# A change to a kernel

A Trainium2 kernel in raw Bass for eight cores. Each change is traced through the code before it is run; then its result is given, and at the end why.

## The inputs

From the reference program:

~~~python
kernel_name = 'mk_sandwich_d1_jaxref_1024_8fa582'
~~~

The reference program's inputs, by name, type and shape, before any split over the cores:

~~~text
L0_attn_x: float32 [8, 4096, 1024]
L0_ffn_slot_init: float32 [64, 1024]
L0_ffn_w1: float32 [2048, 512]
L0_ffn_b1: float32 [512]
L0_ffn_w2: float32 [512, 64]
L0_ffn_b2: float32 [64]
L0_ffn_tau: float32 [1]
L0_ffn_Wih: float32 [3072, 1024]
L0_ffn_Whh: float32 [3072, 1024]
L0_ffn_bih: float32 [3072]
L0_ffn_bhh: float32 [3072]
L0_ffn_wq: float32 [1024, 256]
L0_ffn_bq: float32 [256]
L0_ffn_wk: float32 [1024, 256]
L0_ffn_bk: float32 [256]
L0_ffn_wv: float32 [1024, 1024]
L0_ffn_bv: float32 [1024]
L0_ffn_ln_g: float32 [1024]
L0_ffn_ln_b: float32 [1024]
L0_ffn_wvp: float32 [1024, 1024]
L0_ffn_bvp: float32 [1024]
L0_ffn_wo: float32 [1024, 1024]
L0_ffn_bo: float32 [1024]
~~~

## The kernel

This version passes the check below.

~~~python
import numpy as np
import ml_dtypes
import concourse.bass as bass
import concourse.mybir as mybir
from concourse.bass_utils import run_bass_kernel_spmd
from contextlib import ExitStack
F32 = mybir.dt.float32
BF16 = mybir.dt.bfloat16
AF = mybir.ActivationFunctionType
OP = mybir.AluOpType
AX = mybir.AxisListType.X
P = 128
NT = 32
NP = NT // 2
D = 1024
H = 512
NS = 64
DQ = 256
EPS = 1e-5
NCORES = 8
NX1 = 5
NX3 = 8
GC = 4
NW = 2
NMID = 4
NSL = NW + NMID
NCHUNK = 52
NG = NCHUNK // GC
ROWS = ("bhr", "bhz", "bhn", "bir", "biz", "bin", "bv", "bvp", "g", "b", "bo")
NROW = 2 * len(ROWS)
SELECT = {"r": ("bhr", "bir"), "z": ("bhz", "biz"), "hn": ("bhn",), "in": ("bin",), "bv": ("bv",),
          "bvp": ("bvp",), "g": ("g",), "b": ("b",), "bo0": 0, "bo1": 1}
NSEL = len(SELECT)
BY_TILE = ("stats", "make_x1", "cumsum", "sq_c", "scale2", "make_x2", "sq_x", "make_x3", "trans",
           "evac_t", "slot_in")
ORDER = [
    ("hidden_b", -2), ("top", -3), ("sq_x", -1), ("stats", 6), ("sq_c", 1), ("shift", -3),
    ("make_x2", 0), ("trans", -2), ("hidden_a", -2), ("exps", -3), ("weigh", -3), ("scale2", 1),
    ("sq_x", 0), ("cumsum", 2), ("make_x3", -1), ("slot_in", -8), ("slot_in", -7), ("make_x1", 3),
    ("make_x2", 1), ("gelu_b", -2), ("evac_t", -2), ("make_x3", 0), ("gelu_a", -2), ("stats", 7),
    ("sq_c", 2), ("scale2", 2), ("trans", -1), ("logits", -2), ("cumsum", 3), ("evac_t", -1),
    ("make_x1", 4),
]
class Lane:
    def __init__(self, sem):
        self.sem = sem
        self.count = 0
        self.ops = []
        self.reached = {}
    def _need(self, need):
        out = []
        for tok in need:
            if tok is None:
                continue
            sem, val = tok
            if self.reached.get(id(sem), 0) < val:
                self.reached[id(sem)] = val
                out.append(tok)
        return out
    def put(self, fn, *need):
        w = self._need(need)
        self.count += 1
        self.ops.append((w, fn, self.sem, 1))
        return (self.sem, self.count)
    def quiet(self, fn, *need):
        self.ops.append((self._need(need), fn, None, 0))
    def dma(self, sem, fn, *need):
        self.ops.append((self._need(need), fn, sem, 16))
        return (sem, 16)
    def wait(self, *need):
        self.ops.append((self._need(need), None, None, 0))
    def play(self, eng):
        for waits, fn, sem, inc in self.ops:
            for s, v in waits:
                eng.wait_ge(s, v)
            if fn is None:
                continue
            ins = fn(eng)
            if sem is not None:
                ins.then_inc(sem, inc)
def _build():
    nc = bass.Bass("TRN2", target_bir_lowering=False)
    def din(name, shp, dt=F32):
        return nc.dram_tensor(name, shp, dt, kind="ExternalInput").ap()
    x_d = din("x", [NT * P, D])
    out_d = nc.dram_tensor("out", [NT * P, D], F32, kind="ExternalOutput").ap()
    w1a_d = din("w1a", [P, 8 * H])
    w1b_d = din("w1b", [P, 8 * H])
    w2_d = din("w2", [P, 4 * NS])
    b1_d = din("b1", [H])
    b2_d = din("b2", [NS])
    tau_d = din("tau", [1])
    st_d = din("slotT", [P, 8 * NS])
    spk_d = din("slotP", [P, H])
    whh_d = din("whh", [3, P, 8 * D])
    wmid_d = din("wmid", [NG, P, GC * D])
    rows_d = din("rows", [NROW, H])
    bqk_d = din("bqk", [P, 4])
    wbf_d = nc.dram_tensor("wbf", [NG, P, GC * D], BF16, kind="Internal").ap()
    cmat_d = din("c_mat", [P, 4 * P], BF16)
    ce2_d = din("c_e2", [P, NT])
    cps_d = din("c_ps", [P, P])
    csel_d = din("c_sel", [NS, NSEL * P], BF16)
    x_r = x_d.rearrange("(j p) c -> p j c", p=P)
    out_r = out_d.rearrange("(j p) c -> p j c", p=P)
    def row(ap, n, parts):
        return ap.rearrange("(o j) -> o j", o=1).broadcast_to((parts, n))
    es = ExitStack()
    with es:
        sbt = lambda name, shp, dt=F32: es.enter_context(nc.sbuf_tensor(name, shp, dt))
        nsem = [0]
        def sem(name):
            nsem[0] += 1
            return es.enter_context(nc.semaphore(f"{name}_{nsem[0]}"))
        PE, DV, AC, PO = (Lane(sem(n)) for n in ("pe", "dv", "ac", "po"))
        SP = Lane(None)
        sb_x = sbt("sb_x", [P, NT * D])
        cmat = sbt("cmat", [P, 4 * P], BF16)
        c_e2 = sbt("ce2", [P, NT])
        alpha = sbt("alpha", [P, NT * NS], BF16)
        gh = sbt("gh", [P, 3 * H])
        sT = sbt("sT", [P, 8 * NS], BF16)
        w2 = sbt("w2_s", [P, 4 * NS], BF16)
        b2b = sbt("b2b", [P, NS])
        mv = sbt("mv", [P, NT * 2])
        nm = sbt("nm", [P, NT])
        r1 = sbt("r1", [P, NT])
        sq = sbt("sqs", [P, NT])
        s2 = sq
        vr = sbt("vr", [P, NT])
        r3 = vr
        half = sbt("half", [P, 4])
        tmp = sbt("tmp", [P, 8])
        smT = sbt("smT", [P, 8], BF16)
        smf = sbt("smf", [P, 8])
        crow = sbt("crow", [P, H], BF16)
        brow = sbt("brow", [NS, H], BF16)
        csel = sbt("csel", [NS, NSEL * P], BF16)
        tau = sbt("tau_s", [P, 1])
        itau = sbt("itau", [P, 1])
        bn6 = sbt("bn6", [P, 24])
        wsl = sbt("wsl", [P, NW * GC * D], BF16)
        tri, upr, one, eye = (cmat[:, k * P:(k + 1) * P] for k in range(4))
        R0 = es.enter_context(nc.psum_tensor("R0", [P, D], F32))
        R1 = es.enter_context(nc.psum_tensor("R1", [P, D], F32))
        R2 = es.enter_context(nc.psum_tensor("R2", [P, D], F32))
        R3 = es.enter_context(nc.psum_tensor("R3", [P, D], F32))
        RR = [R0, R1, R2, R3]
        SI = R2[:, 0:H]
        XB = R2[:, H:D].bitcast(BF16)
        BA = R3[:, 0:H]
        BB = R3[:, H:D]
        ea = ExitStack()
        sba = lambda name, shp, dt=F32: ea.enter_context(nc.sbuf_tensor(name, shp, dt))
        x1b = sba("x1b", [P, NX1 * D], BF16)
        w1a = sba("w1a_s", [P, 8 * H], BF16)
        junk = sba("junk", [P, D], BF16)
        xT = sba("xT", [P, 8 * 2 * P], BF16)
        htb = sba("htb", [P, 4 * 2 * P], BF16)
        x3b = sba("x3b_s", [P, NX3 * D], BF16)
        Lb = sba("Lb", [P, 2 * 4 * NS])
        db = sba("db", [P, 4 * NS])
        eb = db
        m8 = sba("m8", [P, 2 * 32])
        zb = sba("zb", [P, 4])
        rz = sba("rz", [P, 4])
        w1b = x3b[:, 4 * D:4 * D + 8 * H]
        rowf = x3b[0:NS, 3 * D:4 * D].bitcast(F32)
        b1r = Lb[0:NS, 0:H]
        xtail = sb_x[:, 24 * D:32 * D].bitcast(BF16)
        whh_at = (xtail[:, 0:8 * D], xtail[:, 8 * D:16 * D], wsl[:])
        def xs(j):
            return sb_x[:, j * D:(j + 1) * D]
        def x1s(j):
            return x1b[:, (j % NX1) * D:(j % NX1 + 1) * D]
        def x3s(j):
            return x3b[:, (j % NX3) * D:(j % NX3 + 1) * D]
        xTv = xT[:].rearrange("p (c t k) -> p c t k", t=2, k=P)
        kc = SP.dma(sem("c"), lambda s: s.dma_start(out=cmat[:], in_=cmat_d))
        xin = {}
        def load_x(a, n, *need):
            k = SP.dma(sem("x"), lambda s: s.dma_start(
                out=sb_x[:, a * D:(a + n) * D].rearrange("p (j c) -> p j c", c=D),
                in_=x_r[:, a:a + n, :]), *need)
            for j in range(a, a + n):
                xin[j] = k
        def gdma(name, out, in_, *need):
            return PO.dma(sem(name), lambda g: g.dma_start(out=out, in_=in_), *need)
        kst = gdma("st", sT[:], st_d)
        krz0 = PO.put(lambda g: g.memset(rowf, 0.0))
        khalf = PO.put(lambda g: g.memset(half[:], -0.5))
        kcz = PO.put(lambda g: g.memset(crow[:], 0.0))
        kbz = PO.put(lambda g: g.memset(brow[:], 0.0))
        load_x(0, 2)
        ke2 = SP.dma(sem("e2"), lambda s: s.dma_start(out=c_e2[:], in_=ce2_d))
        ktau = SP.dma(sem("tau"), lambda s: s.dma_start(out=tau[:], in_=row(tau_d, 1, P)))
        kb1 = SP.dma(sem("b1"), lambda s: s.dma_start(out=b1r, in_=row(b1_d, H, NS)))
        kb2 = SP.dma(sem("b2"), lambda s: s.dma_start(out=b2b[:], in_=row(b2_d, NS, P)))
        load_x(2, 2)
        krow = [SP.dma(sem("rows"), lambda s, o=o: s.dma_start(out=rowf[o:o + NROW, :], in_=rows_d), krz0)
                for o in (0, 32)]
        ksel = SP.dma(sem("sel"), lambda s: s.dma_start(out=csel[:], in_=csel_d))
        for a in range(4, 24, 2):
            load_x(a, 2)
        kw1a = gdma("w1a", w1a[:], w1a_d, xin[0])
        kw1b = gdma("w1b", w1b, w1b_d)
        kw2 = gdma("w2", w2[:], w2_d)
        kwh = {}
        t = DV.put(lambda v: v.tensor_reduce(smf[:], sT[:].rearrange("p (c s) -> p c s", s=NS),
                                             axis=AX, op=OP.add), kst)
        ksm = DV.put(lambda v: v.tensor_scalar(smT[:], smf[:], 1.0 / NS, None, op0=OP.mult), t)
        kst1, kr1, kx1, kC, kq, ks2, kx2, kv, kr3, kx3 = ({} for _ in range(10))
        kT, kxT, khA, khB, kgA, kgB, kL, kLe, kmx, kd, ke, kal, ksi, kag = ({} for _ in range(14))
        tt = {}
        def stats(j):
            b = bn6[:, (j % 2) * 12:(j % 2) * 12 + 12]
            DV.put(lambda v: v.bn_stats(b[:, 0:6], sb_x[:, j * D:j * D + H]), xin[j])
            t = DV.put(lambda v: v.bn_stats(b[:, 6:12], sb_x[:, j * D + H:(j + 1) * D]))
            kag[j] = DV.put(lambda v: v.bn_aggr(mv[:, 2 * j:2 * j + 2], b), t)
            n = 2 if j in (1, 3) else 4 if j > 3 and j % 4 == 3 else 0
            if not n:
                return
            a = j - n + 1
            mvp = mv[:, 2 * a:2 * j + 2].rearrange("p (t k) -> p t k", k=2)
            kn = DV.put(lambda v: v.tensor_scalar(nm[:, a:j + 1], mvp[:, :, 0], -1.0, None, op0=OP.mult), kag[j])
            t = PO.put(lambda g: g.tensor_scalar(r1[:, a:j + 1], mvp[:, :, 1], EPS, 1.0,
                                                 op0=OP.add, op1=OP.mult), kag[j])
            kr = PO.put(lambda g: g.tensor_tensor(r1[:, a:j + 1], r1[:, a:j + 1], half[:, 0:n],
                                                  op=OP.pow), t, khalf)
            for q in range(a, j + 1):
                kst1[q], kr1[q] = kn, kr
        def make_x1(j):
            kx1[j] = PO.put(lambda g: g.tensor_scalar(x1s(j), xs(j), nm[:, j:j + 1], r1[:, j:j + 1],
                                                      op0=OP.add, op1=OP.mult),
                            kr1[j], kst1[j], kC.get(j - NX1 + 2))
        def cumsum(j):
            R = RR[j % 2]
            first = j < 2
            if j >= 2:
                for h in range(2):
                    PE.quiet(lambda e, h=h: e.matmul(R[:, h * H:(h + 1) * H], upr, x1s(j - 2)[:, h * H:(h + 1) * H],
                                                     start=False, stop=False, skip_group_check=True),
                             kx1[j - 2], kx2[j - 2], kq[j - 2])
            if j >= 1:
                for h in range(2):
                    PE.quiet(lambda e, h=h: e.matmul(R[:, h * H:(h + 1) * H], one, x1s(j - 1)[:, h * H:(h + 1) * H],
                                                     start=(j == 1), stop=False, skip_group_check=True),
                             kx1[j - 1], kc)
            PE.quiet(lambda e: e.matmul(R[:, 0:H], tri, x1s(j)[:, 0:H], start=(j == 0), stop=True,
                                        skip_group_check=True), kx1[j], kc)
            kC[j] = PE.put(lambda e: e.matmul(R[:, H:D], tri, x1s(j)[:, H:D], start=(j == 0), stop=True,
                                              skip_group_check=True))
        def sq_c(j):
            kq[j] = AC.put(lambda a: a.activation(junk[:], RR[j % 2][:], AF.Square, scale=1.0 / 32.0,
                                                  accum_out=sq[:, j:j + 1]), kC[j], tt.get("junk"))
            tt["junk"] = kq[j]
        def scale2(j):
            t = PO.put(lambda g: g.tensor_tensor(s2[:, j:j + 1], sq[:, j:j + 1], c_e2[:, j:j + 1], op=OP.add),
                       kq[j], ke2)
            ks2[j] = PO.put(lambda g: g.tensor_tensor(s2[:, j:j + 1], s2[:, j:j + 1], half[:, 0:1], op=OP.pow), t)
        def make_x2(j):
            kx2[j] = DV.put(lambda v: v.scalar_tensor_tensor(xs(j), RR[j % 2][:], s2[:, j:j + 1], xs(j),
                                                             op0=OP.mult, op1=OP.add), ks2[j], kx1[j])
        def sq_x(j):
            kv[j] = AC.put(lambda a: a.activation(junk[:], xs(j), AF.Square, bias=nm[:, j:j + 1],
                                                  accum_out=vr[:, j:j + 1]), kx2[j], tt.get("junk"))
            tt["junk"] = kv[j]
        def make_x3(j):
            t = PO.put(lambda g: g.tensor_scalar(r3[:, j:j + 1], vr[:, j:j + 1], 1.0 / D, EPS,
                                                 op0=OP.mult, op1=OP.add), kv[j])
            t = PO.put(lambda g: g.tensor_tensor(r3[:, j:j + 1], r3[:, j:j + 1], half[:, 0:1], op=OP.pow), t)
            kx3[j] = PO.put(lambda g: g.tensor_scalar(x3s(j), xs(j), nm[:, j:j + 1], r3[:, j:j + 1],
                                                      op0=OP.add, op1=OP.mult),
                            t, kx2[j], ksi.get(j - NX3), kT.get(j - NX3), kc0 if 4 <= j < NX3 else None,
                            *(kbr if j == 3 else ()))
        def trans(j):
            for dc in range(8):
                fn = lambda e, dc=dc: e.transpose(XB[:, dc * P:(dc + 1) * P],
                                                  x3s(j)[:, dc * P:(dc + 1) * P], eye)
                if dc < 7:
                    PE.quiet(fn, kx3[j], kxT.get(j - 1))
                else:
                    kT[j] = PE.put(fn)
        def evac_t(j):
            kxT[j] = DV.put(lambda v: v.tensor_copy(xTv[:, :, j % 2, :],
                                                    XB.rearrange("p (c k) -> p c k", k=P)),
                            kT[j], khA.get(j // 2 - 1), khB.get(j // 2 - 1))
        def hidden(i, bank, jcs, out, *need):
            for q, jc in enumerate(jcs):
                ob = bank[:, q * 2 * P:(q + 1) * 2 * P]
                for dc in range(8):
                    PE.quiet(lambda e, jc=jc, dc=dc, ob=ob, q=q: e.matmul(
                        ob, w1a[:, dc * H + jc * P:dc * H + (jc + 1) * P],
                        xT[:, dc * 2 * P:(dc + 1) * 2 * P], start=(q == 0 and dc == 0), stop=False,
                        skip_group_check=True), kxT[2 * i], kxT[2 * i + 1], kw1a, *need)
                out[i] = PE.put(lambda e, jc=jc, ob=ob: e.matmul(
                    ob, crow[:, jc * P:(jc + 1) * P], one.unsqueeze(1).broadcast_to((P, 2, P)),
                    start=False, stop=True, skip_group_check=True), *kcr)
        def hidden_a(i):
            hidden(i, BA, (0, 1), khA, kLe.get(i - 1))
        def hidden_b(i):
            hidden(i, BB, (2, 3), khB, kgB.get(i - 1), tt.get("ghB"))
        def gelu_a(i):
            kgA[i] = AC.put(lambda a: a.activation(htb[:, 0:H], BA, AF.Gelu), khA[i], kL.get(i - 1))
        def gelu_b(i):
            kgB[i] = AC.put(lambda a: a.activation(htb[:, H:D], BB, AF.Gelu), khB[i], kL.get(i - 1))
        def logits(i):
            for t2 in range(2):
                for jc in range(4):
                    fn = lambda e, t2=t2, jc=jc: e.matmul(
                        BA[:, t2 * NS:(t2 + 1) * NS], htb[:, jc * 2 * P + t2 * P:jc * 2 * P + (t2 + 1) * P],
                        w2[:, jc * NS:(jc + 1) * NS], start=(t2 == 0 and jc == 0), stop=(jc == 3),
                        skip_group_check=True)
                    if t2 == 1 and jc == 3:
                        kL[i] = PE.put(fn)
                    else:
                        PE.quiet(fn, kgA[i], kgB[i], kw2)
        def Lg(k):
            return Lb[:, (k % 2) * 4 * NS:(k % 2 + 1) * 4 * NS]
        def m8g(k, r):
            v = m8[:, (k % 2) * 32:(k % 2 + 1) * 32].rearrange("p (t k) -> p t k", k=8)
            return v[:, :, r:r + 1].broadcast_to((P, 4, NS))
        def by4(ap):
            return ap.rearrange("p (t s) -> p t s", s=NS)
        def top(i):
            k, o = i // 2, (i % 2) * 2 * NS
            lo = Lg(k)[:, o:o + 2 * NS]
            kLe[i] = DV.put(lambda v: v.tensor_tensor(
                lo.rearrange("p (t s) -> p t s", s=NS), BA[:, 0:2 * NS].rearrange("p (t s) -> p t s", s=NS),
                b2b[:].unsqueeze(1).broadcast_to((P, 2, NS)), op=OP.add), kL[i], kb2, kal.get(4 * k - 5))
            for t2 in range(2):
                q = (k % 2) * 32 + (i % 2) * 16 + 8 * t2
                kmx[i] = DV.put(lambda v, t2=t2, q=q: v.max(out=m8[:, q:q + 8], in_=lo[:, t2 * NS:(t2 + 1) * NS]),
                                kLe[i])
        def shift(i):
            if i % 2:
                k = i // 2
                kd[k] = DV.put(lambda v: v.tensor_tensor(by4(db[:]), by4(Lg(k)), m8g(k, 0), op=OP.subtract),
                               kmx[i], ke.get(k - 1))
        def exps(i):
            if i % 2:
                k = i // 2
                AC.quiet(lambda a: a.preload_act_table(AF.Exp))
                ke[k] = AC.put(lambda a: a.activation(eb[:], db[:], AF.Exp, scale=itau[:]), kd[k], kit,
                               kal.get(4 * k - 1))
                if k < NT // 4 - 1:
                    AC.quiet(lambda a: a.preload_act_table(AF.Gelu))
        def weigh(i):
            if i % 2:
                k = i // 2
                m = DV.put(lambda v: v.tensor_tensor(by4(Lg(k)), by4(Lg(k)), m8g(k, 7), op=OP.is_ge), kd[k])
                t = DV.put(lambda v: v.tensor_tensor(eb[:], eb[:], Lg(k), op=OP.mult), ke[k], m)
                t = DV.put(lambda v: v.tensor_reduce(zb[:], by4(eb[:]), axis=AX, op=OP.add), t)
                t = DV.put(lambda v: v.reciprocal(rz[:], zb[:]), t)
                t = DV.put(lambda v: v.tensor_tensor(
                    by4(alpha[:, 4 * k * NS:4 * (k + 1) * NS]), by4(eb[:]),
                    rz[:].unsqueeze(2).broadcast_to((P, 4, NS)), op=OP.mult), t)
                for q in range(4 * k, 4 * k + 4):
                    kal[q] = t
        def slot_in(j):
            for dc in range(8):
                fn = lambda e, dc=dc: e.matmul(SI[:, dc * NS:(dc + 1) * NS], x3s(j)[:, dc * P:(dc + 1) * P],
                                               alpha[:, j * NS:(j + 1) * NS], start=(j == 0 and dc == 0),
                                               stop=(j == NT - 1), skip_group_check=True)
                if dc < 7:
                    PE.quiet(fn, kal[j], kx3[j])
                else:
                    ksi[j] = PE.put(fn)
        kgh = {}
        def add_rows(out, what, first=True, *need):
            k = list(SELECT).index(what)
            return PE.put(lambda e: e.matmul(out, csel[:, k * P:(k + 1) * P], brow[:], start=first, stop=False,
                                             skip_group_check=True), ksel, *kbr, *need)
        def gate_h(g, bank, *need):
            add_rows(bank, ("r", "z", "hn")[g], True, *need)
            for dc in range(8):
                for h in range(2):
                    fn = lambda e, dc=dc, h=h: e.matmul(
                        bank[h * NS:(h + 1) * NS, :], sT[:, dc * NS:(dc + 1) * NS],
                        whh_at[g][:, dc * D + h * H:dc * D + (h + 1) * H], start=False, stop=(dc == 7),
                        skip_group_check=True)
                    if dc == 7 and h == 1:
                        t = PE.put(fn)
                    else:
                        PE.quiet(fn, kwh[g], kst, *need)
            kgh[g] = AC.put(lambda a: a.activation(gh[:, g * H:(g + 1) * H], bank, AF.Identity), t)
            return t
        def const_sum():
            for dc in range(8):
                fn = lambda e, dc=dc: e.matmul(
                    SI[0:NS, :], smT[:, dc:dc + 1].broadcast_to((P, NS)), w1b[:, dc * H:(dc + 1) * H],
                    start=(dc == 0), stop=(dc == 7))
                if dc < 7:
                    PE.quiet(fn, kw1b, ksm)
            return PE.put(fn)
        def const_row():
            t = DV.put(lambda v: v.tensor_tensor(b1r, SI[0:NS, :], b1r, op=OP.add), kc0, kb1)
            a = DV.put(lambda v: v.tensor_copy(crow[0:1, :], b1r[0:1, :]), t, kcz)
            h = DV.put(lambda v: v.tensor_copy(htb[32:33, 0:H], b1r[32:33, :]), t)
            b = DV.put(lambda v: v.tensor_tensor(crow[32:33, :], b1r[32:33, :], htb[32:33, 0:H], op=OP.subtract),
                       h, kcz)
            return a, b
        def bias_rows():
            a = DV.put(lambda v: v.tensor_copy(brow[0:32, :], rowf[0:32, :]), kbz, *krow)
            h = DV.put(lambda v: v.tensor_copy(htb[32:64, H:D], rowf[32:64, :]), *krow)
            b = DV.put(lambda v: v.tensor_tensor(brow[32:64, :], rowf[32:64, :], htb[32:64, H:D], op=OP.subtract),
                       h, kbz)
            return a, b
        def tau_row():
            t = DV.put(lambda v: v.tensor_reduce(tmp[:, 0:1], tau[:], axis=AX, op=OP.max,
                                                 apply_absolute_value=True), ktau)
            t = DV.put(lambda v: v.tensor_scalar(tmp[:, 1:2], tmp[:, 0:1], 0.1, None, op0=OP.add), t)
            return DV.put(lambda v: v.reciprocal(itau[:], tmp[:, 1:2]), t)
        AC.quiet(lambda a: a.preload_act_table(AF.Gelu))
        STAGE = dict(stats=stats, make_x1=make_x1, cumsum=cumsum, sq_c=sq_c, scale2=scale2, make_x2=make_x2,
                     sq_x=sq_x, make_x3=make_x3, trans=trans, evac_t=evac_t, slot_in=slot_in, hidden_a=hidden_a,
                     hidden_b=hidden_b, gelu_a=gelu_a, gelu_b=gelu_b, logits=logits, top=top, shift=shift,
                     exps=exps, weigh=weigh)
        WHH_AT = {1: 0, 3: 1, 5: 2}
        GATE_AT = {5: 0, 8: 1, 11: 2}
        CAST_AT = {8: (2,), 9: (3,), 10: (4,), 11: (5,), 12: (7, 9), 13: (11,), 14: (6,)}
        def slot(g):
            w = g % NSL
            return (wsl[:, w * GC * D:(w + 1) * GC * D] if w < NW else
                    msl[:, (w - NW) * GC * D:(w - NW + 1) * GC * D])
        DN = R1[:, 0:NS]
        def weight_sum(tiles):
            for j in tiles:
                t = PE.put(lambda e, j=j: e.matmul(DN, one, alpha[:, j * NS:(j + 1) * NS], start=(j == 0),
                                                   stop=(j == NT - 1), skip_group_check=True), kal[j], kx2[NT - 1])
            return t
        tw = {}
        kcast = {}
        for i in range(-4, NP + 6):
            if i in GATE_AT:
                g = GATE_AT[i]
                t = gate_h(g, BB, kgB[i - 3])
                tt["ghB"] = kgh[g]
                if g < 2:
                    load_x(24 + 4 * g, 2, t)
                    load_x(26 + 4 * g, 2, t)
                else:
                    tt["slots"] = t
            if i == 1:
                kbr = bias_rows()
                kit = tau_row()
            if i == 2:
                kc0 = const_sum()
                kcr = const_row()
            if i in WHH_AT:
                g = WHH_AT[i]
                kwh[g] = gdma("whh", whh_at[g], whh_d[g], *((kc0,) if g == 2 else ()))
            if i in CAST_AT:
                for g in CAST_AT[i]:
                    kcast[g] = gdma("cast", wbf_d[g], wmid_d[g])
            if i == 12:
                for g in range(NW):
                    tw[g] = gdma("wm", slot(g), wmid_d[g], tt["slots"])
            if i == NP + 2:
                weight_sum(range(0, NT - 4))
            if i == NP + 3:
                kdn = weight_sum(range(NT - 4, NT))
            for name, off in ORDER:
                n = 2 * i + off if name in BY_TILE else i + off
                if 0 <= n < (NT if name in BY_TILE else NP):
                    STAGE[name](n)
        ea.close()
        em = ExitStack()
        sbm = lambda name, shp, dt=F32: em.enter_context(nc.sbuf_tensor(name, shp, dt))
        msl = sbm("msl", [P, NMID * GC * D], BF16)
        spk = sbm("spk", [P, H])
        c_ps = sbm("cps", [P, P])
        aT = sbm("aT", [P, NP * P], BF16)
        siT = sbm("siT", [P, H], BF16)
        svd = sbm("svd", [P, D], BF16)
        snb = svd[:, 0:H]
        snT = svd[:, H:D]
        vb = siT
        svT = sbm("svT", [P, 8 * 2 * NS], BF16)
        svf = wsl[:, 4 * D:6 * D].bitcast(F32)
        dnr = sbm("dnr", [P, NS])
        qd = sbm("qd", [P, 2 * P], BF16)
        kTs = sbm("kTs", [P, 2 * NS], BF16)
        bqk = sbm("bqk_s", [P, 4])
        ebd = sbm("ebd", [P, P], BF16)
        ebT = sbm("ebT", [P, P], BF16)
        sm = sbm("smx", [P, 16])
        st3 = sbm("st3", [P, 4])
        last_c = kC[NT - 1]
        last_h = khA[NP - 1]
        last_l = kL[NP - 1]
        last_si = ksi[NT - 1]
        last_al = kal[NT - 1]
        last_sqx = kv[NT - 1]
        after_ab = (last_h, last_l, last_si, last_al, last_c, last_sqx)
        kuse = {}
        def wch(c):
            return slot(c // GC)[:, (c % GC) * D:(c % GC + 1) * D]
        def fetch(g):
            free = ((kuse[GC * (g - NSL) + GC - 1],) if g >= NSL else (last_c,) if g == NW else
                    (last_c, last_h) if g == NW + 1 else (last_h, last_l, last_sqx) if g == NW + 2 else after_ab)
            if g in kcast:
                tw[g] = SP.dma(sem("w"), lambda e: e.dma_start(out=slot(g), in_=wbf_d[g]), kcast[g], *free)
            else:
                tw[g] = gdma("w", slot(g), wmid_d[g], *free)
        for g in range(NW, NSL):
            fetch(g)
        stream = iter(range(NSL, NG))
        def feed(n):
            for _ in range(n):
                g = next(stream, None)
                if g is not None:
                    fetch(g)
        kspk = SP.dma(sem("spk"), lambda e: e.dma_start(out=spk[:], in_=spk_d), *after_ab)
        kps = SP.dma(sem("ps"), lambda e: e.dma_start(out=c_ps[:], in_=cps_d), *after_ab)
        kbqk = SP.dma(sem("bqk"), lambda e: e.dma_start(out=bqk[:], in_=bqk_d), *after_ab)
        t = DV.put(lambda v: v.tensor_scalar(dnr[:], DN, 1e-8, None, op0=OP.add), kdn, *after_ab)
        t = DV.put(lambda v: v.reciprocal(dnr[:], dnr[:]), t)
        ksiT = DV.put(lambda v: v.tensor_tensor(
            siT[:].rearrange("p (c s) -> p c s", s=NS), SI.rearrange("p (c s) -> p c s", s=NS),
            dnr[:].unsqueeze(1).broadcast_to((P, 8, NS)), op=OP.mult), t, last_si)
        AC.quiet(lambda a: a.preload_act_table(AF.Exp), last_al)
        kebd = DV.put(lambda v: v.memset(ebd[:], 0.0))
        def proj(bank, lhs, c0, klhs, rows, *need):
            if rows:
                add_rows(bank, rows, True, *need)
            for dc in range(8):
                for h in range(2):
                    fn = lambda e, dc=dc, h=h: e.matmul(
                        bank[h * NS:(h + 1) * NS, :], lhs[:, dc * NS:(dc + 1) * NS],
                        wch(c0 + dc)[:, h * H:(h + 1) * H], start=(dc == 0 and not rows), stop=(dc == 7),
                        skip_group_check=True)
                    if h == 1:
                        kuse[c0 + dc] = PE.put(fn)
                    else:
                        PE.quiet(fn, tw[(c0 + dc) // GC], klhs, *need)
            return kuse[c0 + 7]
        G_R, G_Z, G_N = BA, BB, R0[:, 0:H]
        kr = proj(G_R, siT, 0, ksiT, None, kLe[NP - 1])
        feed(2)
        pr = gh[:, 0:H]
        pz = gh[:, H:D]
        hn = gh[:, D:D + H]
        t = DV.put(lambda v: v.tensor_tensor(pr, G_R, pr, op=OP.add), kr, kgh[0])
        t = AC.put(lambda a: a.activation(pr, pr, AF.Tanh, scale=0.5), t)
        khn = DV.put(lambda v: v.scalar_tensor_tensor(hn, pr, 1.0, hn, op0=OP.add, op1=OP.mult), t, kgh[2])
        kz = proj(G_Z, siT, 8, ksiT, None, kgB[NP - 1])
        feed(2)
        t = DV.put(lambda v: v.tensor_tensor(pz, G_Z, pz, op=OP.add), kz, kgh[1])
        kzt = AC.put(lambda a: a.activation(pz, pz, AF.Tanh, scale=0.5), t)
        kzs = DV.put(lambda v: v.scalar_tensor_tensor(spk[:], pz, 1.0, spk[:], op0=OP.add, op1=OP.mult), kzt, kspk)
        komz = DV.put(lambda v: v.tensor_scalar(pz, pz, -0.5, 0.5, op0=OP.mult, op1=OP.add), kzs)
        kaT = {}
        def alpha_t(q):
            PT = R0[:, H:D].bitcast(BF16)
            for k in range(4):
                fn = lambda e, k=k: e.transpose(PT[:, k * P:(k + 1) * P],
                                                alpha[:, (4 * q + k) * P:(4 * q + k + 1) * P], eye)
                if k < 3:
                    PE.quiet(fn, kal[8 * q + 7], kx2[NT - 2], kaT.get(q - 1))
                else:
                    t = PE.put(fn)
            kaT[q] = AC.put(lambda a: a.activation(aT[:, 4 * q * P:4 * (q + 1) * P], PT[:, 0:4 * P], AF.Identity),
                            t, *after_ab)
        for q in range(4):
            alpha_t(q)
        kn = proj(G_N, siT, 16, ksiT, "in", kx2[NT - 2])
        feed(2)
        t = DV.put(lambda v: v.scalar_tensor_tensor(hn, hn, 0.5, G_N, op0=OP.mult, op1=OP.add), kn, khn)
        kgn = t
        t = AC.put(lambda a: a.activation(hn, hn, AF.Tanh), t)
        t = DV.put(lambda v: v.tensor_tensor(hn, hn, pz, op=OP.mult), t, komz)
        ksn = DV.put(lambda v: v.scalar_tensor_tensor(snb, spk[:], 0.5, hn, op0=OP.mult, op1=OP.add), t, kzs, *after_ab)
        ksnf = DV.put(lambda v: v.scalar_tensor_tensor(hn, spk[:], 0.5, hn, op0=OP.mult, op1=OP.add), ksn)
        def turn(dst, src, ksrc, dup=1):
            for k in range(4):
                fn = lambda e, k=k: e.transpose(XB[:, k * P:(k + 1) * P], src[:, k * P:(k + 1) * P], eye)
                if k < 3:
                    PE.quiet(fn, ksrc, *tt["xb"])
                else:
                    t = PE.put(fn)
            xv = XB[:, 0:4 * P].rearrange("p (k h s) -> p k h s", h=2, s=NS)
            view = lambda u: dst.rearrange("p (h k u s) -> p k h u s", h=2, k=4, u=dup)[:, :, :, u, :]
            tt["xb"] = [DV.put(lambda v: v.tensor_copy(view(0), xv), t)]
            if dup == 2:
                tt["xb"].append(AC.put(lambda a: a.activation(view(1), xv, AF.Identity), t, tt["xb"][0]))
            return tt["xb"]
        tt["xb"] = [kxT[NT - 1]]
        ksnT = turn(snT, snb, ksn)
        QK = R0[:, 0:H]
        for m in range(4):
            for dc in range(8):
                c = 24 + dc // 2
                o = (dc % 2) * H + m * P
                fn = lambda e, m=m, dc=dc, c=c, o=o: e.matmul(
                    QK[:, m * NS:(m + 1) * NS], wch(c)[:, o:o + P], snT[:, dc * NS:(dc + 1) * NS],
                    start=(m == 0 and dc == 0), stop=(dc == 7), skip_group_check=True)
                if m == 3 and dc % 2 == 1:
                    kuse[c] = PE.put(fn)
                else:
                    PE.quiet(fn, tw[c // GC], *ksnT, kgn)
        kqk = kuse[27]
        feed(1)
        for kc2 in range(2):
            tq = DV.put(lambda v, k=kc2: v.tensor_scalar(
                qd[:, k * P:(k + 1) * P].rearrange("p (u s) -> p u s", s=NS),
                QK[:, k * NS:(k + 1) * NS].unsqueeze(1).broadcast_to((P, 2, NS)), bqk[:, k:k + 1], 1.0 / 16.0,
                op0=OP.add, op1=OP.mult), kqk, kbqk)
            tk = DV.put(lambda v, k=kc2: v.tensor_scalar(
                kTs[:, k * NS:(k + 1) * NS], QK[:, (2 + k) * NS:(3 + k) * NS], bqk[:, 2 + k:3 + k], None,
                op0=OP.add), kqk, kbqk)
        SC = R1[:, H:H + NS]
        for k in range(2):
            fn = lambda e, k=k: e.matmul(SC, qd[:, k * P:(k + 1) * P], kTs[:, k * NS:(k + 1) * NS],
                                         start=(k == 0), stop=(k == 1))
            if k == 0:
                PE.quiet(fn, tq, tk, kx2[NT - 1])
            else:
                t = PE.put(fn)
        t = DV.put(lambda v: v.tensor_reduce(sm[:, 0:1], SC, axis=AX, op=OP.max), t)
        t = DV.put(lambda v: v.tensor_scalar(sm[:, 1:2], sm[:, 0:1], -1.0, None, op0=OP.mult), t)
        for h in range(2):
            te = AC.put(lambda a, h=h: a.activation(
                ebd[h * NS:(h + 1) * NS, h * NS:(h + 1) * NS], SC[h * NS:(h + 1) * NS, :], AF.Exp,
                bias=sm[h * NS:(h + 1) * NS, 1:2], accum_out=sm[h * NS:(h + 1) * NS, 2:3]), t, kebd)
        krz = DV.put(lambda v: v.reciprocal(sm[:, 3:4], sm[:, 2:3]), te)
        t = PE.put(lambda e: e.transpose(XB[:, 0:P], ebd[:], eye), te, *tt["xb"])
        kebT = DV.put(lambda v: v.tensor_copy(ebT[:], XB[:, 0:P]), t)
        tt["xb"] = [kebT]
        kvp = proj(BA, snT, 28, ksnT[0], "bv", kr, khn)
        feed(2)
        kvb = AC.put(lambda a: a.activation(vb[:], BA, AF.Identity), kvp, kn)
        kav = PE.put(lambda e: e.matmul(BB, ebT[:], vb[:], start=True, stop=True), kebT, kvb, kzt)
        GB, BB2 = SI, R1[:, 0:H]
        kgg = add_rows(GB, "g", True, ksiT)
        kgg = add_rows(BB2, "b", True, ksiT)
        yv = pr
        t = DV.put(lambda v: v.scalar_tensor_tensor(yv, BB, sm[:, 3:4], hn, op0=OP.mult, op1=OP.add), kav, krz, ksnf)
        t = DV.put(lambda v: v.bn_stats(bn6[:, 0:6], yv), t)
        t = DV.put(lambda v: v.bn_aggr(st3[:, 0:2], bn6[:, 0:6]), t)
        t = DV.put(lambda v: v.tensor_tensor(st3[:, 2:3], st3[:, 0:1], st3[:, 0:1], op=OP.mult), t)
        PSM = R1[:, H:H + 3]
        t = PE.put(lambda e: e.matmul(PSM, c_ps[:], st3[:, 0:3], start=True, stop=True), t, kps)
        t = DV.put(lambda v: v.tensor_copy(sm[:, 4:7], PSM), t)
        ta = DV.put(lambda v: v.tensor_scalar(sm[:, 7:8], sm[:, 4:5], -1.0, None, op0=OP.mult), t)
        tb_ = DV.put(lambda v: v.scalar_tensor_tensor(sm[:, 8:9], sm[:, 4:5], sm[:, 7:8], sm[:, 6:7],
                                                      op0=OP.mult, op1=OP.add), ta)
        t = DV.put(lambda v: v.scalar_tensor_tensor(sm[:, 9:10], sm[:, 5:6], EPS, sm[:, 8:9],
                                                    op0=OP.add, op1=OP.add), tb_)
        kyr = PO.put(lambda g: g.tensor_tensor(sm[:, 10:11], sm[:, 9:10], half[:, 0:1], op=OP.pow), t)
        t = DV.put(lambda v: v.scalar_tensor_tensor(yv, yv, sm[:, 7:8], GB, op0=OP.add, op1=OP.mult), ta, kgg)
        kyn = DV.put(lambda v: v.scalar_tensor_tensor(snb, yv, sm[:, 10:11], BB2, op0=OP.mult, op1=OP.add),
                     t, kyr, kgg)
        kynT = turn(siT[:], snb, kyn)
        ksv = proj(BA, siT, 36, kynT[0], "bvp", kvb)
        feed(1)
        ksvb = AC.put(lambda a: a.activation(vb[:], BA, AF.Identity), ksv)
        ksvT = turn(svT[:], vb, ksvb, dup=2)
        S2 = R0
        for h in range(2):
            add_rows(S2[:, h * H:(h + 1) * H], f"bo{h}", True, tk, kaT[3])
        for dc in range(8):
            for h in range(2):
                fn = lambda e, dc=dc, h=h: e.matmul(
                    S2[:, h * H:(h + 1) * H], svT[:, dc * P:(dc + 1) * P], wch(44 + dc)[:, h * H:(h + 1) * H],
                    start=False, stop=(dc == 7), skip_group_check=True)
                if dc == 7 and h == 1:
                    ks2v = PE.put(fn)
                else:
                    PE.quiet(fn, tw[(44 + dc) // GC], *ksvT)
        t = AC.put(lambda a: a.activation(svf, S2[:], AF.Identity, accum_out=sm[:, 11:12]), ks2v, *after_ab)
        t = DV.put(lambda v: v.tensor_scalar(sm[:, 12:13], sm[:, 11:12], -1.0 / D, None, op0=OP.mult), t)
        ksvd = DV.put(lambda v: v.tensor_scalar(svd[:], svf, sm[:, 12:13], None, op0=OP.add), t)
        kP, kf = {}, {}
        sout = []
        for j in range(NT + 1):
            if j < NT:
                R = RR[j % 4]
                r = (j % 2) * NS
                for h in range(2):
                    fn = lambda e, h=h, R=R, r=r, j=j: e.matmul(
                        R[:, h * H:(h + 1) * H], aT[r:r + NS, (j // 2) * P:(j // 2 + 1) * P],
                        svd[r:r + NS, h * H:(h + 1) * H], start=True, stop=True)
                    if h == 0:
                        PE.quiet(fn, ksvd, kaT[j // 8], kf.get(j - 4))
                    else:
                        kP[j] = PE.put(fn)
                junk2 = svT
                t = AC.put(lambda a, R=R, j=j: a.activation(junk2[:], R[:], AF.Square, scale=1.0 / 32.0,
                                                            accum_out=sq[:, j:j + 1]),
                           kP[j], tt["junk"] if j else ks2v)
                tt["junk"] = t
                t = PO.put(lambda g, j=j: g.tensor_scalar(s2[:, j:j + 1], sq[:, j:j + 1], EPS, 1.0,
                                                          op0=OP.add, op1=OP.mult), t)
                ks2[j] = PO.put(lambda g, j=j: g.tensor_tensor(s2[:, j:j + 1], s2[:, j:j + 1], half[:, 0:1],
                                                               op=OP.pow), t)
                kf[j] = DV.put(lambda v, R=R, j=j: v.scalar_tensor_tensor(
                    xs(j), R[:], s2[:, j:j + 1], xs(j), op0=OP.mult, op1=OP.add), ks2[j])
                sout.append(SP.dma(sem("out"), lambda s, j=j: s.dma_start(out=out_r[:, j, :], in_=xs(j)), kf[j]))
        SP.wait(*sout)
        em.close()
        blk = es.enter_context(nc.Block())
        @blk.sync
        def _(s):
            SP.play(s)
        @blk.gpsimd
        def _(g):
            PO.play(g)
        @blk.vector
        def _(v):
            DV.play(v)
        @blk.scalar
        def _(a):
            AC.play(a)
        @blk.tensor
        def _(e):
            PE.play(e)
    return nc
def _consts():
    tri = np.triu(np.ones((P, P)))
    cm = np.concatenate([tri, np.ones((P, P)) - tri, np.ones((P, P)), np.eye(P)], axis=1)
    t = np.arange(NT * P, dtype=np.float64).reshape(NT, P).T
    e2 = (EPS * (t + 1.0) ** 2).astype(np.float32)
    k = np.arange(P) % NS
    ps = (0.5 * (k[:, None] == k[None, :])).astype(np.float32)
    sel = np.zeros((NS, NSEL, P))
    for k, what in enumerate(SELECT.values()):
        for base in (0, 32):
            if isinstance(what, int):
                sel[base + 2 * ROWS.index("bo") + what, k, :] = 1.0
                continue
            for name in what:
                for h in range(2):
                    sel[base + 2 * ROWS.index(name) + h, k, h * NS:(h + 1) * NS] = 1.0
    sel = sel.reshape(NS, NSEL * P).astype(ml_dtypes.bfloat16)
    return cm.astype(ml_dtypes.bfloat16), np.ascontiguousarray(e2), ps, sel
def _chunks(w):
    return np.ascontiguousarray(w.reshape(8, P, w.shape[1]))
def kernel(**inputs):
    nc = _build()
    f = {k.replace("L0_ffn_", ""): np.ascontiguousarray(np.asarray(v, dtype=np.float32))
         for k, v in inputs.items()}
    x = f["L0_attn_x"]
    cm, e2, ps, sel = _consts()
    pm = lambda w: np.ascontiguousarray(w.reshape(-1, P, w.shape[1]).transpose(1, 0, 2).reshape(P, -1))
    wihT = f["Wih"].T
    whhT = f["Whh"].T
    wqk = np.concatenate([f["wq"], f["wk"]], axis=1)
    wmid = np.concatenate(
        [_chunks(np.ascontiguousarray(wihT[:, g * D:(g + 1) * D])) for g in range(3)]
        + [wqk.reshape(4, 2, P, H).transpose(0, 2, 1, 3).reshape(4, P, D)]
        + [_chunks(f[k]) for k in ("wv", "wvp", "wo")], axis=0)
    shared = {
        "w1a": pm(f["w1"][:D]), "w1b": pm(f["w1"][D:]), "w2": pm(f["w2"]),
        "b1": f["b1"], "b2": f["b2"], "tau": f["tau"],
        "slotT": pm(np.ascontiguousarray(f["slot_init"].T)),
        "slotP": np.concatenate([f["slot_init"][:, :H], f["slot_init"][:, H:]], axis=0),
        "whh": np.stack([pm(np.ascontiguousarray(whhT[:, g * D:(g + 1) * D])) for g in range(3)]),
        "wmid": np.ascontiguousarray(wmid.reshape(NG, GC, P, D).transpose(0, 2, 1, 3)).reshape(NG, P, GC * D),
        "rows": np.concatenate([f["bhh"], f["bih"]] + [f[k] for k in ("bv", "bvp", "ln_g", "ln_b", "bo")])
        .reshape(NROW, H),
        "bqk": np.ascontiguousarray(np.concatenate([f["bq"].reshape(2, P), f["bk"].reshape(2, P)]).T),
        "c_mat": cm, "c_e2": e2, "c_ps": ps, "c_sel": sel,
    }
    in_maps = [dict(shared, x=np.ascontiguousarray(x[c])) for c in range(NCORES)]
    res = run_bass_kernel_spmd(nc, in_maps, core_ids=list(range(NCORES)))
    return np.stack([r["out"] for r in res.results], axis=0)
~~~

## The check

Each version is built for the chip and then run in the instruction-level simulator with its race detector on. The run must end, and the outputs must be finite and agree with the reference within bounds. A version can fail by a data race, a semaphore race, a deadlock, NaN or inf, wrong values, a read of memory that it has not written, or a refusal by the build. The simulator fills memory that was never written with NaN and refuses most reads of bytes that still belong to an earlier tile.

## Change 1, to the kernel above

~~~diff
--- before.py
+++ after.py
@@ -19,11 +19,13 @@
 EPS = 1e-5
 NCORES = 8
 NX1 = 5
+NPAIRED = 12
 NX3 = 8
 GC = 4
 NW = 2
-NMID = 4
-NSL = NW + NMID
+NC = 1
+NMID = 3
+NSL = NW + NC + NMID
 NCHUNK = 52
 NG = NCHUNK // GC
 ROWS = ("bhr", "bhz", "bhn", "bir", "biz", "bin", "bv", "bvp", "g", "b", "bo")
@@ -96,7 +98,6 @@
     wmid_d = din("wmid", [NG, P, GC * D])
     rows_d = din("rows", [NROW, H])
     bqk_d = din("bqk", [P, 4])
-    wbf_d = nc.dram_tensor("wbf", [NG, P, GC * D], BF16, kind="Internal").ap()
     cmat_d = din("c_mat", [P, 4 * P], BF16)
     ce2_d = din("c_e2", [P, NT])
     cps_d = din("c_ps", [P, P])
@@ -140,6 +141,7 @@
         itau = sbt("itau", [P, 1])
         bn6 = sbt("bn6", [P, 24])
         wsl = sbt("wsl", [P, NW * GC * D], BF16)
+        x1b = sbt("x1b", [P, NX1 * D], BF16)
         tri, upr, one, eye = (cmat[:, k * P:(k + 1) * P] for k in range(4))
         R0 = es.enter_context(nc.psum_tensor("R0", [P, D], F32))
         R1 = es.enter_context(nc.psum_tensor("R1", [P, D], F32))
@@ -152,7 +154,6 @@
         BB = R3[:, H:D]
         ea = ExitStack()
         sba = lambda name, shp, dt=F32: ea.enter_context(nc.sbuf_tensor(name, shp, dt))
-        x1b = sba("x1b", [P, NX1 * D], BF16)
         w1a = sba("w1a_s", [P, 8 * H], BF16)
         junk = sba("junk", [P, D], BF16)
         xT = sba("xT", [P, 8 * 2 * P], BF16)
@@ -176,7 +177,6 @@
         def x3s(j):
             return x3b[:, (j % NX3) * D:(j % NX3 + 1) * D]
         xTv = xT[:].rearrange("p (c t k) -> p c t k", t=2, k=P)
-        kc = SP.dma(sem("c"), lambda s: s.dma_start(out=cmat[:], in_=cmat_d))
         xin = {}
         def load_x(a, n, *need):
             k = SP.dma(sem("x"), lambda s: s.dma_start(
@@ -186,25 +186,28 @@
                 xin[j] = k
         def gdma(name, out, in_, *need):
             return PO.dma(sem(name), lambda g: g.dma_start(out=out, in_=in_), *need)
+        def adma(name, out, in_, *need):
+            return AC.dma(sem(name), lambda a: a.dma_start(out=out, in_=in_), *need)
+        load_x(0, 2)
+        load_x(2, 2)
         kst = gdma("st", sT[:], st_d)
         krz0 = PO.put(lambda g: g.memset(rowf, 0.0))
         khalf = PO.put(lambda g: g.memset(half[:], -0.5))
         kcz = PO.put(lambda g: g.memset(crow[:], 0.0))
         kbz = PO.put(lambda g: g.memset(brow[:], 0.0))
-        load_x(0, 2)
-        ke2 = SP.dma(sem("e2"), lambda s: s.dma_start(out=c_e2[:], in_=ce2_d))
-        ktau = SP.dma(sem("tau"), lambda s: s.dma_start(out=tau[:], in_=row(tau_d, 1, P)))
-        kb1 = SP.dma(sem("b1"), lambda s: s.dma_start(out=b1r, in_=row(b1_d, H, NS)))
-        kb2 = SP.dma(sem("b2"), lambda s: s.dma_start(out=b2b[:], in_=row(b2_d, NS, P)))
-        load_x(2, 2)
-        krow = [SP.dma(sem("rows"), lambda s, o=o: s.dma_start(out=rowf[o:o + NROW, :], in_=rows_d), krz0)
-                for o in (0, 32)]
-        ksel = SP.dma(sem("sel"), lambda s: s.dma_start(out=csel[:], in_=csel_d))
-        for a in range(4, 24, 2):
-            load_x(a, 2)
+        kc = adma("c", cmat[:], cmat_d)
+        ke2 = adma("e2", c_e2[:], ce2_d)
+        krow = [adma("rows", rowf[o:o + NROW, :], rows_d, krz0) for o in (0, 32)]
+        ktau = adma("tau", tau[:], row(tau_d, 1, P), xin[0])
+        kb1 = adma("b1", b1r, row(b1_d, H, NS))
+        kb2 = adma("b2", b2b[:], row(b2_d, NS, P))
+        ksel = adma("sel", csel[:], csel_d, xin[2])
         kw1a = gdma("w1a", w1a[:], w1a_d, xin[0])
         kw1b = gdma("w1b", w1b, w1b_d)
         kw2 = gdma("w2", w2[:], w2_d)
+        load_x(4, 2, kw1a)
+        for a in range(6, 24, 2):
+            load_x(a, 2)
         kwh = {}
         t = DV.put(lambda v: v.tensor_reduce(smf[:], sT[:].rearrange("p (c s) -> p c s", s=NS),
                                              axis=AX, op=OP.add), kst)
@@ -217,7 +220,7 @@
             DV.put(lambda v: v.bn_stats(b[:, 0:6], sb_x[:, j * D:j * D + H]), xin[j])
             t = DV.put(lambda v: v.bn_stats(b[:, 6:12], sb_x[:, j * D + H:(j + 1) * D]))
             kag[j] = DV.put(lambda v: v.bn_aggr(mv[:, 2 * j:2 * j + 2], b), t)
-            n = 2 if j in (1, 3) else 4 if j > 3 and j % 4 == 3 else 0
+            n = (2 if j % 2 else 0) if j < NPAIRED else (4 if j % 4 == 3 else 0)
             if not n:
                 return
             a = j - n + 1
@@ -417,12 +420,11 @@
                      hidden_b=hidden_b, gelu_a=gelu_a, gelu_b=gelu_b, logits=logits, top=top, shift=shift,
                      exps=exps, weigh=weigh)
         WHH_AT = {1: 0, 3: 1, 5: 2}
-        GATE_AT = {5: 0, 8: 1, 11: 2}
-        CAST_AT = {8: (2,), 9: (3,), 10: (4,), 11: (5,), 12: (7, 9), 13: (11,), 14: (6,)}
+        GATE_AT = {5: 0, 7: 1, 9: 2}
         def slot(g):
             w = g % NSL
-            return (wsl[:, w * GC * D:(w + 1) * GC * D] if w < NW else
-                    msl[:, (w - NW) * GC * D:(w - NW + 1) * GC * D])
+            ten, k = (wsl, w) if w < NW else (x1b, 0) if w == NW else (msl, w - NW - NC)
+            return ten[:, k * GC * D:(k + 1) * GC * D]
         DN = R1[:, 0:NS]
         def weight_sum(tiles):
             for j in tiles:
@@ -430,7 +432,6 @@
                                                    stop=(j == NT - 1), skip_group_check=True), kal[j], kx2[NT - 1])
             return t
         tw = {}
-        kcast = {}
         for i in range(-4, NP + 6):
             if i in GATE_AT:
                 g = GATE_AT[i]
@@ -450,17 +451,25 @@
             if i in WHH_AT:
                 g = WHH_AT[i]
                 kwh[g] = gdma("whh", whh_at[g], whh_d[g], *((kc0,) if g == 2 else ()))
-            if i in CAST_AT:
-                for g in CAST_AT[i]:
-                    kcast[g] = gdma("cast", wbf_d[g], wmid_d[g])
-            if i == 12:
+            if i == 10:
                 for g in range(NW):
                     tw[g] = gdma("wm", slot(g), wmid_d[g], tt["slots"])
+            if i == NP:
+                tw[NW] = gdma("wm", slot(NW), wmid_d[NW], kC[NT - 1])
             if i == NP + 2:
                 weight_sum(range(0, NT - 4))
             if i == NP + 3:
                 kdn = weight_sum(range(NT - 4, NT))
             for name, off in ORDER:
+                if name == "stats" and 2 * i + 4 < NPAIRED:
+                    continue
+                if name == "stats" and 2 * i + 4 == NPAIRED:
+                    off -= 2
+                if (name, off) == ORDER[-1]:
+                    for j in ((2 * i + 4, 2 * i + 5) if 2 * i + 4 < NPAIRED else
+                              (NPAIRED + 2, NPAIRED + 3) if 2 * i + 4 == NPAIRED else ()):
+                        if j >= 0:
+                            stats(j)
                 n = 2 * i + off if name in BY_TILE else i + off
                 if 0 <= n < (NT if name in BY_TILE else NP):
                     STAGE[name](n)
@@ -497,13 +506,10 @@
         def wch(c):
             return slot(c // GC)[:, (c % GC) * D:(c % GC + 1) * D]
         def fetch(g):
-            free = ((kuse[GC * (g - NSL) + GC - 1],) if g >= NSL else (last_c,) if g == NW else
-                    (last_c, last_h) if g == NW + 1 else (last_h, last_l, last_sqx) if g == NW + 2 else after_ab)
-            if g in kcast:
-                tw[g] = SP.dma(sem("w"), lambda e: e.dma_start(out=slot(g), in_=wbf_d[g]), kcast[g], *free)
-            else:
-                tw[g] = gdma("w", slot(g), wmid_d[g], *free)
-        for g in range(NW, NSL):
+            free = ((kuse[GC * (g - NSL) + GC - 1],) if g >= NSL else
+                    (last_h,) if g == NW + NC else (last_h, last_l, last_sqx) if g == NW + NC + 1 else after_ab)
+            tw[g] = gdma("w", slot(g), wmid_d[g], *free)
+        for g in range(NW + NC, NSL):
             fetch(g)
         stream = iter(range(NSL, NG))
         def feed(n):
~~~

### Trace

1. The diff, hunk by hunk.
 - Constants: `NPAIRED = 12`, `NC = 1`, `NMID` 4 to 3; `NSL` stays 2+1+3 = 6.
 - The DRAM tensor `wbf` is gone.
 - `x1b` moves from scope `ea` to `es`, so it lives to the end.
 - Start-up loads: `cmat`, `c_e2`, the rows, `tau`, `b1`, `b2` and `csel` go to the scalar queue through `adma`; x tiles 0 to 3 go first on SP; `load_x(4, 2, kw1a)` is gated.
 - `stats`: the group size is 2 below tile 12 and 4 after.
 - `GATE_AT` becomes 5, 7, 9; `slot` maps w == 2 to `x1b`; the casts are gone; the `wsl` loads come at i == 10 and slot 2 at i == NP.
 - The order loop moves `stats`; `fetch` drops the `wbf` route and changes `free`.

2. Start-up queues: can SP, Pool and ACT wait in a ring? SP issues x 0 to 3 with no wait. Pool issues `st`, does four memsets, then `w1a` waits on `xin[0]`, which SP has already issued. SP then waits on `kw1a`. ACT waits on `krz0` (a Pool memset with no wait), then `xin[0]` and `xin[2]`. No edge returns, so no ring exists. `rowf` is written by the DMAs after `krz0`, and `bias_rows` waits on `*krow`. `cumsum` waits on `kc`, `scale2` on `ke2`, `top` on `kb2`, `add_rows` on `ksel`; each token keeps its name. Each DMA has its own semaphore, and 16 is the full count the Trainium skill (DMA: Bandwidth & Descriptors) asks for. A transpose uses `eye` from `cmat` only after `kx3`, which follows `cumsum` and its `kc` on the same PE lane.

3. `stats` order. For i = -2, just before `make_x1(0)`, stats 0 and 1 run; j = 1 gives n = 2, a = 0, so `kr1[0]` and `kr1[1]` exist. For i = 3 the pair is 10, 11. For i = 4, 2i+4 = 12: offsets 6 and 7 become 4 and 5, giving tiles 12 and 13, and the tail adds 14 and 15. At j = 15, n = 4 and a = 12, before `make_x1(12)` is traced. At i = 5: stats 16, 17 and `make_x1` 13, 14. At i = 6: stats 18, 19, then `make_x1(16)`, with group 16..19 set at j = 19. At i = 12: 30 and 31. Does the `off -= 2` spoil the test `(name, off) == ORDER[-1]`? That entry is `("make_x1", 4)`, while the changed one is named `stats`, so it does not match. Every tile is computed once, and no dictionary key is missing.

4. Gates. Gate 0 at i = 5 waits on `kgB[2]`; gate 1 at i = 7 on `kgB[4]`; gate 2 at i = 9 on `kgB[6]`. `gelu_b` has offset -2, so index 6 is traced at i = 8, and the next `hidden_b(7)` comes at i = 9 after the gate and waits on `tt["ghB"]`. The whh loads are issued at 1, 3 and 5, ahead of their gates. x tiles 24 to 27 load after gate 0, tiles 28 to 31 after gate 1; `stats(28)` comes at i = 11. The `wsl` refill at i = 10 waits on `tt["slots"]`, the last read of gate 2. These orders hold.

5. Slot 2 in `x1b`. The load at i == NP waits on `kC[NT - 1]`; `cumsum(31)` was traced at i = 14. The readers of `x1b` are the `cumsum` matmuls, and the Trainium skill (TensorE) says matmuls complete in program order, so that token covers every reader. The writers `make_x1` all precede it through `kx1`. The 8192 bytes of the slot fit in 10240.

6. The three `msl` slots over dead `ea` storage, assuming stack placement. `ea` now begins with `w1a` (8192 bytes), then `junk` 2048, `xT` 4096, `htb` 2048, then `x3b`. Slot 0 covers `w1a`, freed by `last_h`. Slot 1 covers the next 8192 bytes, freed by `last_h`, `last_l` and `last_sqx`. Slot 2 starts `x3b` and uses `after_ab`. The waits cover the bytes.

7. Does everything fit? The persistent `x1b` is 5·1024·2 = 10240 bytes, while the tail gives up one slot of 8192. So the tail grows by 2048 bytes, and the sum has to be formed. `es`, bytes per partition: `sb_x` 131072, `cmat` 1024, `ce2` 128, `alpha` 4096, `gh` 6144, `sT` 1024, `w2` 512, `b2b` 256, `mv` 256, `nm`, `r1`, `sq`, `vr` 512, `half`, `tmp`, `smT`, `smf` 96, `crow` 1024, `brow` 1024, `csel` 10·128·2 = 2560, `tau`, `itau`, `bn6` 104, `wsl` 16384. Total 166216; with `x1b` 176456.

8. First phase: `w1a` 8192, `junk` 2048, `xT` 4096, `htb` 2048, `x3b` 16384, `Lb` 2048, `db` 1024, `m8` 256, `zb` and `rz` 32 give 36128. The peak is 212584, the same as before the change, since `x1b` only moved.

9. Tail: `msl` 24576, `spk` 2048, `cps` 512, `aT` 4096, `siT` 1024, `svd` 2048, `svT` 2048, `dnr` 256, `qd` 512, `kTs` 256, `bqk` 16, `ebd` 256, `ebT` 256, `smx` 64, `st3` 16 give 37984. The peak is 176456 + 37984 = 214440. The passing kernel had 166216 + 46176 = 212392 here.

10. The limit. The Trainium skill (SBUF) gives 224 KiB active less 16 KiB of descriptor scratch: 229376 − 16384 = 212992. The passing peaks, 212584 and 212392, lie under it by 408 and 600. The new tail lies 1448 bytes over it, before any padding. `msl` itself fits; the total is first crossed among the later tensors: up to `svT` the running sum is 176456 + 36352 = 212808, `dnr` brings 213064, which is past 212992. Nothing in scope `es` is released before `em` opens, so no bytes return.

11. Weighing. The orderings of the new DMAs, gates, slots and statistics close. The sum over the limit is met on every build, before any instruction runs. The remaining doubt is whether the allocator's bound is exactly 208 KiB, which the skill gives with an approximate sign; the two earlier peaks just under it agree with it. The forecast is a refusal for lack of SBUF space when `dnr` is allocated.

Verdict before the run: the build refuses it (chance of passing: 12 in 100).

### Result

The version was refused by the build.

~~~text
AssertionError: ran out of SBUF while allocating tensor svT (dt.bfloat16[128, 1024]); need 2048B, have 1984B (base=227360, top=229344)
  line 746, in kernel: nc = _build()
  line 488, in _build: svT = sbm("svT", [P, 8 * 2 * NS], BF16)
  line 478, in <lambda>: sbm = lambda name, shp, dt=F32: em.enter_context(nc.sbuf_tensor(name, shp, dt))
~~~

## Trying a fix

Step 10 found it, one tensor late: padding moves the refusal from `dnr` to `svT` (2048 needed, 1984 left). With the later tensors the tail is about 1700 bytes over, so `svT` takes the idle fifth tile of `x1b`, exactly 2048 bytes.

~~~diff
--- before.py
+++ after.py
@@ -486,5 +486,5 @@
         snT = svd[:, H:D]
         vb = siT
-        svT = sbm("svT", [P, 8 * 2 * NS], BF16)
+        svT = x1b[:, GC * D:NX1 * D]
         svf = wsl[:, 4 * D:6 * D].bitcast(F32)
         dnr = sbm("dnr", [P, NS])
@@ -662,5 +662,5 @@
         feed(1)
         ksvb = AC.put(lambda a: a.activation(vb[:], BA, AF.Identity), ksv)
-        ksvT = turn(svT[:], vb, ksvb, dup=2)
+        ksvT = turn(svT, vb, ksvb, dup=2)
         S2 = R0
         for h in range(2):
@@ -693,5 +693,5 @@
                         kP[j] = PE.put(fn)
                 junk2 = svT
-                t = AC.put(lambda a, R=R, j=j: a.activation(junk2[:], R[:], AF.Square, scale=1.0 / 32.0,
+                t = AC.put(lambda a, R=R, j=j: a.activation(junk2, R[:], AF.Square, scale=1.0 / 32.0,
                                                             accum_out=sq[:, j:j + 1]),
                            kP[j], tt["junk"] if j else ks2v)
~~~

The tail should end near 229024, about 320 bytes under 229344. Slot 2 uses only the first four tiles of `x1b`. The fifth was last read by `cumsum(31)`, and both writers of `svT` come after `after_ab`, which holds `last_c`. The tensors behind `svT` move down 2048 bytes over `Lb` and `db`, whose uses `after_ab` also covers. The remaining risk is an ordering fault in the unrun part of the change. Chance of passing: 88 in 100.

The patched version passed the check.

The pass confirms that the build now fits and that the check finds no race, so the patch cures the fault; it was not run on a chip. The change is kept and the patch adds no wait. Two phrases are false: "both writers of `svT`" omits the later `junk2` activation, and "over `Lb` and `db`" omits `m8`, under `ebT`, `smx` and `st3`. Both hazards are still covered. The phrase "padding moves the refusal" claims more than the message shows: it gives only a base and a top, and does not say how much of the difference from the raw sum is padding. The predicted end near 229024 was not printed.

## Why change 1 failed

Scopes in one stack set the rule: the tail's peak is what `es` holds plus what `em` opens, and closing `ea` returns only what `ea` owned. Before the change `x1b` was in `ea`, so its bytes came back for the tail. The change moved it to `es`, while the smaller `NMID` returned only one slot, 2048 bytes less than the tail lost.

On a chip. The build refuses this version, so no program exists and nothing reaches a chip.

The trace in hindsight. The forecast of a refusal was right. Steps 7, 9 and 10 decided it. The raw sum in step 10, "`dnr` brings 213064, which is past 212992", is right as arithmetic but leaves out padding and builder overhead; step 11 is false where it concludes that the refusal comes "when `dnr` is allocated". The raw sum left `svT` 184 bytes of room, but the real base stands 216 bytes above sizes plus 16384, and the top 32 bytes below 229376. The result settles step 11's doubt about the bound: it lies close to 208 KiB. The refusal did not test the orderings in steps 2 to 6; the patched version ran with them and the check found no fault.

To carry over. When a buffer moves from a closed scope to one that stays open, add up the bytes of each later phase against the limit, and leave a few hundred bytes for overhead before saying which tensor fails.
